# A change to a kernel

A Trainium2 kernel in raw Bass. Each change is traced through the code before it is run; then its result is given, and at the end why.

## The inputs

The reference program's inputs, by name, type and shape:

~~~text
L0_attn_x: float32 [8, 512, 256]
L0_attn_ln_w: float32 [256]
L0_attn_ln_b: float32 [256]
L0_attn_Wq: float32 [256, 256]
L0_attn_Wk: float32 [256, 256]
L0_attn_Wv: float32 [256, 512]
L0_attn_Wg: float32 [256, 512]
L0_attn_g_norm_w: float32 [128]
L0_attn_Wo: float32 [512, 256]
L0_ffn_wqkv: float32 [2, 256, 1536]
L0_ffn_q_scale: float32 [2, 64]
L0_ffn_k_scale: float32 [2, 64]
L0_ffn_wo: float32 [2, 512, 256]
L0_ffn_ln_g: float32 [2, 256]
L0_ffn_ln_b: float32 [2, 256]
L0_ffn_w1: float32 [2, 256, 1364]
L0_ffn_b1: float32 [2, 1364]
L0_ffn_w2: float32 [2, 682, 256]
L0_ffn_b2: float32 [2, 256]
L1_attn_W_DQ: float32 [256, 64]
L1_attn_W_UQ: float32 [64, 256]
L1_attn_W_QR: float32 [64, 128]
L1_attn_W_DKV: float32 [256, 64]
L1_attn_W_UK: float32 [64, 256]
L1_attn_W_UV: float32 [64, 256]
L1_attn_W_KR: float32 [256, 8]
L1_attn_W_O: float32 [256, 256]
L1_ffn_gate_w: float32 [256, 8]
L1_ffn_w1: float32 [8, 256, 1024]
L1_ffn_w2: float32 [8, 1024, 256]
~~~

## The kernel

This version passes the check below. Parts that the changes do not touch are left out, as marked.

~~~python
import concourse.bass as bass
from concourse import mybir
from contextlib import ExitStack
import numpy as np
F32 = mybir.dt.float32
BF16 = mybir.dt.bfloat16
I32 = mybir.dt.int32
ALU = mybir.AluOpType
ACT = mybir.ActivationFunctionType
AX = mybir.AxisListType
P = 128
B, T, D = 8, 512, 256
NT = T // P
DC = D // P
# ... lines 15 to 17 left out
DEPTH, HEADS, DH, WINDOW = 2, 8, 64, 128
INNER = HEADS * DH
HID = 682
HCH = 120
NHC = 6
HSZ = [min(HCH, HID - HCH * c) for c in range(NHC)]
# ... lines 24 to 26 left out
SQ24 = float(np.sqrt(np.float32(LDH + LDR)))
E, F = 8, 1024
# ... lines 29 to 37 stand in the diff
        for t in range(NT):
            j += ([("xT", t + 1)] if t + 1 < NT else []) + [("v", t)]
# ... lines 40 to 91 left out
    at, cols, firsts, before = 0, [], [], []
# ... lines 93 to 102 left out
def build(nc, I, O):
    x_d = I["x"].rearrange("b (t p) c -> b p t c", p=P)
    out_d = O.rearrange("b (t p) c -> (b t) p c", p=P)
    scratch = lambda n, s, dt=F32: nc.dram_tensor(n, s, dt, kind="Internal").ap()
    S = {
        "cur": scratch("cur_s", [B, P, NT, D]),
# ... lines 109 to 124 stand in the diff
    colsA, beforeA = ring(act_jobs(l))
    colsD, beforeD = ring(dve_jobs(l))
    ctx = ExitStack()
    with ctx:
        def sb(name, shape, dt=F32):
            return ctx.enter_context(nc.sbuf_tensor(f"L{l}_{name}", shape, dt))
        def sem(name):
            return ctx.enter_context(nc.semaphore(f"L{l}_{name}"))
# ... lines 133 to 142 left out
        for n, shape in (second if l else first) + both + layer:
# ... lines 144 to 146 left out
        St = sb("St", [P, NT, 2, DH])
        ident = sb("ident", [P, P])
        identb = sb("identb", [P, P], BF16)
        tri = sb("tri", [P, P])
# ... lines 151 to 157 stand in the diff
        z = sb("z", [P, NT, D])
        zT = sb("zT", [P, DC, T])
# ... lines 160 to 192 left out
        hT = qkT.rearrange("p c n -> p (c n)")[:, 0:NHC * T].rearrange("p (c n) -> p c n", c=NHC)
# ... lines 194 to 207 left out
        if l:
            Vaug = sb("Vaug", [P, NT, LH, 32])
            iota8 = sb("iota8", [P, NT, E])
# ... lines 211 to 217 stand in the diff
            rows_i = sb("rows_i", [P, 2 * NT], I32)
            zero_in = sem("zero_in")
        attn = z
        attnT = zT
        s2 = s_tm
# ... lines 223 to 234 left out
        loaded = sem("loaded")
# ... lines 236 to 239 left out
        def bsem(name):
            s = sem(name)
            per_batch.append(s)
            return s
        x_in = bsem("x_in")
# ... lines 245 to 249 left out
        v_step = bsem("v_step")
# ... lines 251 to 262 left out
        stores = bsem("stores")
        arrive = bsem("arrive")
        p_const = sem("p_const")
        go = {e: sem("go_" + e) for e in ("pe", "act", "dve", "pool")}
        if l == 0:
            var_first = sem("var_first")
            rstd_first = sem("rstd_first")
# ... lines 270 to 274 left out
        else:
# ... lines 276 to 278 left out
            kpad = bsem("kpad")
            lexp = bsem("lexp")
# ... lines 281 to 286 stand in the diff
        others = [n for n in W if n not in names]
        @block.sync
        def _(sp):
            for n in names:
                sp.dma_start(W[n][:], source[n]).then_inc(loaded, 16)
            if l:
                sp.dma_start(cin[:], S["cur"][0]).then_inc(loaded, 16)
            else:
                sp.dma_start(x_tm[:], x_d[0]).then_inc(loaded, 16)
            for n in others:
                sp.dma_start(W[n][:], source[n]).then_inc(loaded_rest, 16)
# ... lines 298 to 303 stand in the diff
                    sp.dma_start(s_tm[:], S["s"][b]).then_inc(x_in, 16)
                else:
                    sp.wait_ge(norm, NT)
                    sp.dma_start(x_tm[:], x_d[following]).then_inc(next_in, 16)
                for t in range(NT):
                    sp.wait_ge(outD, DJ["wo", t] + 1)
                    sp.dma_start(hB[1:P, t, :], cur[0:P - 1, t, P:D]).then_inc(shifted[t], 16)
                    if t == 0:
                        sp.dma_start(hB[0:1, 0, :], I["zrow"]).then_inc(shifted[t], 16)
                    else:
                        sp.dma_start(hB[0:1, t, :], cur[P - 1:P, t - 1, P:D]).then_inc(shifted[t], 16)
                if l == 0:
                    sp.wait_ge(outD, DJ["w2", NT - 1] + 1)
                    sp.dma_start(S["cur"][b], cur[:]).then_inc(stores, 16)
                    sp.wait_ge(outD, DJ["rout", NT - 1] + 1)
                    sp.dma_start(S["s"][b], s_tm[:]).then_inc(stores, 16)
                    sp.wait_ge(stores, 32)
                else:
# ... lines 322 to 332 stand in the diff
                sp.wait_ge(arrive, 4)
                for s in per_batch:
                    sp.sem_clear(s)
                for g in go.values():
                    sp.sem_inc(g, 1)
            with sp.Fori(0, B - 1) as b:
                batch(b, b + 1)
            batch(B - 1, B - 1)
            if l:
                sp.dma_start(S["count"], counts[:, 0, :]).then_inc(zero_in, 16)
# ... lines 343 to 349 stand in the diff
            def slotA(name):
                k = AJ[name]
                assert k == na[0], (name, k, na[0])
# ... lines 353 to 376 left out
            def latent_attention():
# ... lines 378 to 406 left out
                def values(g):
                    pe.wait_ge(masked, 4 * g + 4)
                    pe.wait_ge(outA, AJ["lv", NT - 1] + 1)
                    ps = slotA(("av", g))
                    for kt, off in enumerate(KEYS):
                        for i in range(4):
                            last = nc.tensor.matmul(ps[32 * i:32 * i + 32, kt * P:T], Vaug[:, kt, 4 * g + i, :],
                                                    Pl[:, g % 2, i, off:off + T - kt * P], start=(kt == 0), stop=(kt == NT - 1))
                    last.then_inc(mmA, 1)
# ... lines 416 to 584 left out
                    project(ps[:, 0:D], lambda c: hT[0:rows[c], c, tile_cols(t)], lambda c: W["w2"][0:rows[c], c, :], NHC).then_inc(mmD, 1)
# ... lines 586 to 613 left out
            def latent_attention():
                for t in range(NT):
                    act.wait_ge(outD, DJ["w2", t] + 1)
                    nc.scalar.activation(z[:, t, :], cur[:, t, :], ACT.Silu).then_inc(fin_silu, 1)
                for t in range(NT):
                    by_channel(("x1T", t), t)
                for t in range(NT):
                    ps = take(("lv", t))
                    nc.scalar.copy(Vaug[:, t, :, 0:LDH], ps[:, 0:D].rearrange("p (h d) -> p h d", h=LH)).then_inc(outA, 1)
                def av(g):
                    ps = take(("av", g))
                    nc.scalar.copy(aT[:, g, :], ps[:, 0:T]).then_inc(outA, 1)
                def pad_keys(g, i):
                    r = slice(32 * i, 32 * i + 32)
                    nc.scalar.copy(Kpad[r, g % 2, i, :], KT[r, g, :]).then_inc(kpad, 1)
                act.wait_ge(outD, DJ["kc", 0] + 1)
                for i in range(4):
                    pad_keys(0, i)
                act.wait_ge(outD, DJ["rt",] + 1)
                nc.scalar.activation(rt[:, 1], rt[:, 0], ACT.Exp).then_inc(a_step, 1)
                for g in range(LG):
                    for i in range(4):
                        act.wait_ge(outD, DJ["sc", 4 * g + i] + 1)
                        ph = Pl[:, g % 2, i, :]
                        nc.scalar.activation(ph, ph, ACT.Exp, scale=1.0 / SQ24).then_inc(lexp, 1)
                        if g < LG - 1:
                            pad_keys(g + 1, i)
                    if g > 0:
                        av(g - 1)
                av(LG - 1)
                for t in range(NT):
                    ps = take(("attnT", t))
                    nc.scalar.copy(attnT[:, :, t * P:(t + 1) * P], ps[:, 0:D].rearrange("p (c n) -> p c n", c=DC)).then_inc(outA, 1)
# ... lines 647 to 722 left out
        def _(pool):
            n = [0]
            def step(ins):
                n[0] += 1
                ins.then_inc(p_const, 1)
                pool.wait_ge(p_const, n[0])
            step(nc.gpsimd.memset(ident[:], 0.0))
            step(nc.gpsimd.affine_select(out=ident[:], in_=ident[:], compare_op=ALU.not_equal, fill=1.0, base=0,
                                         pattern=[[-1, P]], channel_multiplier=1))
            step(nc.gpsimd.tensor_copy(identb[:], ident[:]))
            step(nc.gpsimd.memset(tri[:], 1.0))
            step(nc.gpsimd.affine_select(out=tri[:], in_=tri[:], compare_op=ALU.is_ge, fill=0.0, base=0,
                                         pattern=[[1, P]], channel_multiplier=-1))
            step(nc.gpsimd.memset(maskw[:], 0.0))
            step(nc.gpsimd.affine_select(out=maskw[:, 0, :], in_=maskw[:, 0, :], compare_op=ALU.is_ge, fill=-1e30, base=0,
                                         pattern=[[1, P]], channel_multiplier=-1))
            step(nc.gpsimd.affine_select(out=maskw[:, 1, :], in_=maskw[:, 1, :], compare_op=ALU.is_ge, fill=-1e30, base=0,
                                         pattern=[[-1, P]], channel_multiplier=1))
            step(nc.gpsimd.memset(half[:], -0.5))
            if l:
                for e in range(E):
                    step(nc.gpsimd.memset(iota8[:, :, e:e + 1], float(E - e)))
                    step(nc.gpsimd.memset(region[:, :, e:e + 1], float(e * REG)))
# ... lines 746 to 751 stand in the diff
                step(nc.gpsimd.memset(Vaug[:], 0.0))
                step(nc.gpsimd.memset(Vaug[:, :, :, LDH:LDH + 1], 1.0))
# ... lines 754 to 762 left out
            with pool.Fori(0, B) as b:
# ... lines 764 to 779 left out
                if l:
                    norm_scale(0)
                    norm_scale(1)
                    for g in range(LG):
                        pool.wait_ge(outD, DJ["lq", g] + 1)
                        nc.gpsimd.tensor_tensor(QT[:, g, :], rm1[:, g % 2, :], rm2[:, g % 2, :], ALU.add).then_inc(lq_rdy, 1)
                    for h in range(LH):
                        pool.wait_ge(lexp, h + 1)
                        ph = Pl[:, (h // 4) % 2, h % 4, :]
                        nc.gpsimd.tensor_tensor(ph[:, 0:P], ph[:, 0:P], tri[:], ALU.mult)
                        nc.gpsimd.tensor_tensor(ph[:, 512:640], ph[:, 512:640], tri[:], ALU.mult)
                        pair = ph[:, 896:1152].rearrange("p (a n) -> p a n", a=2)
                        nc.gpsimd.tensor_tensor(pair, pair, tri[:].unsqueeze(1).broadcast_to((P, 2, P)), ALU.mult).then_inc(masked, 1)
# ... lines 793 to 803 stand in the diff
                pool.wait_ge(go["pool"], 1)
                pool.sem_clear(go["pool"])
        @block.vector
        def _(dve):
# ... lines 808 to 814 left out
            def step(ins):
                ns[0] += 1
                ins.then_inc(v_step, 1)
                dve.wait_ge(v_step, ns[0])
# ... lines 819 to 845 left out
            def router_pick(k):
# ... lines 847 to 854 left out
                else:
                    nc.vector.tensor_tensor(rt[:, 3], rt[:, 5], rt[:, 6], ALU.add).then_inc(chosen, 1)
# ... lines 857 to 860 left out
            def router_ranks():
                ps = take(("rank",))
                rank = ps[:, 0:NT * E].rearrange("p (t e) -> p t e", t=NT)
                total = ps[:, NT * E:2 * NT * E].rearrange("p (t e) -> p t e", t=NT)
                for t in range(NT):
                    step(nc.vector.tensor_tensor(counts[:, t + 1], total[:, t], counts[:, t], ALU.add))
                nc.vector.tensor_tensor(rt[:, 1], rank, counts[:, 0:NT], ALU.add).then_inc(outD, 1)
                dve.wait_ge(outD, DJ["rank",] + 1)
            def router_rows():
                step(nc.vector.tensor_tensor(rt[:, 2], rt[:, 1], region[:], ALU.add))
                for k in range(TOPK):
# ... lines 872 to 877 stand in the diff
                if t == 0:
                    dve.wait_ge(x_in, 32)
                dve.wait_ge(fin_silu, t + 1)
                step(nc.vector.tensor_tensor(z[:, t, :], z[:, t, :], s_tm[:, t, :], ALU.mult))
# ... lines 882 to 888 stand in the diff
                for t in range(NT):
                    ln_apply(t, [x_tm[:, t, :]], xn)
# ... lines 891 to 894 left out
                nc.vector.tensor_tensor(rm2[:, 0, :], ps[:, T:2 * T], W["lsin"][:], ALU.mult).then_inc(outD, 1)
# ... lines 896 to 898 left out
                for g in range(LG):
                    ps = take(("kc", g))
                    nc.vector.tensor_tensor(KT[:, g, :], ps[:, 0:T], KrT, ALU.add).then_inc(outD, 1)
# ... lines 902 to 907 left out
                for h in range(LH):
# ... lines 909 to 913 left out
                    ph = Pl[:, g % 2]
                    ps = take(("sa", h))
                    nc.vector.tensor_scalar(ph[:, i, 0:512], ps, 80.0, -80.0, ALU.min, ALU.max).then_inc(outD, 1)
                    ps = take(("sb", h))
                    nc.vector.tensor_scalar(ph[:, i, 512:1024], ps, 80.0, -80.0, ALU.min, ALU.max).then_inc(outD, 1)
                    ps = take(("sc", h))
                    nc.vector.tensor_scalar(ph[:, i, 1024:1280], ps[:, 0:256], 80.0, -80.0, ALU.min, ALU.max).then_inc(outD, 1)
# ... lines 921 to 929 left out
                        router_rows()
# ... lines 931 to 936 stand in the diff
                    nc.vector.tensor_copy(s2[:, t, :], ps[:, 0:D]).then_inc(outD, 1)
            def by_token(g):
                ps = take(("aTM", g))
                pv = ps.rearrange("p (t h d) -> p t h d", t=NT, h=4)
                rg = rd[:, :, 4 * g:4 * g + 4]
                step(nc.vector.reciprocal(rg, pv[:, :, :, LDH]))
                nc.vector.tensor_tensor(attn[:, :, 4 * g * LDH:4 * (g + 1) * LDH].rearrange("p t (h d) -> p t h d", h=4), pv[:, :, :, 0:LDH],
                                        rg.unsqueeze(3).broadcast_to((P, NT, 4, LDH)), ALU.mult).then_inc(outD, 1)
# ... lines 945 to 954 left out
            if l == 0:
                for t in range(NT):
                    nc.vector.bn_stats(stat[:, t, 0, :], x_tm[:, t, :]).then_inc(var_first, 1)
                    dve.wait_ge(var_first, 2 * t + 1)
                    nc.vector.bn_aggr(mv[:, t, :], stat[:, t, 0:1, :]).then_inc(var_first, 1)
# ... lines 960 to 966 stand in the diff
                    dve.wait_ge(rinv_rdy, t + 1)
                    nc.vector.tensor_tensor(heads(qk[:, t, :], 16), heads(qk[:, t, :], 16), per_head(rinv[:, t, :], DH), ALU.mult).then_inc(qk_rdy, 1)
                for t in range(NT):
                    ps = take(("qk", t))
                    pv = ps[:].rearrange("p (a h d) -> p a h d", a=2, h=8)
                    o1 = qk[:, t, :].rearrange("p (a h d) -> p a h d", a=2, h=8)
                    o2 = rot[:, t % 2, :].rearrange("p (a h d) -> p a h d", a=2, h=8)
                    if t >= 2:
                        dve.wait_ge(rinv_rdy, t - 1)
# ... lines 976 to 983 stand in the diff
                    if t:
# ... lines 985 to 996 left out
                if l == 0:
                    for t in range(NT):
                        ps = take(("rqk", t))
                        pv = ps[:, 0:512].rearrange("p (h a d) -> p h a d", h=8, a=2)
                        o1 = rqk[:, t, :].rearrange("p (h a d) -> p h a d", h=8, a=2)
                        o2 = rot[:, t % 2, 0:512].rearrange("p (h a d) -> p h a d", h=8, a=2)
# ... lines 1003 to 1013 left out
                        nc.vector.tensor_reduce(mx[:, u, :], heads(pA[:, colsA[AJ["S", u]]], 4)[:, :, lo:256], AX.X, ALU.max, negate=True).then_inc(mx_rdy, 1)
# ... lines 1015 to 1100 left out
                for t in range(NT):
                    ps = take(("w2", t))
                    nc.vector.tensor_tensor(cur[:, t, :], ps[:, 0:D], cur[:, t, :], ALU.add).then_inc(outD, 1)
# ... lines 1104 to 1110 left out
                if l == 0:
                    for t in range(NT):
# ... lines 1113 to 1135 stand in the diff
        k128 = sb("k128", [P, B * T // P])
        full = sb("full", [P, E, B * T // P])
        tl = sb("tl", [P, E])
        end = sb("end", [P, E + 1])
        jot = sb("jot", [P, NTILES])
        past = sb("past", [P, NTILES, E])
        tmp = sb("tmp", [P, NTILES, E])
        ex = sb("ex", [P, NTILES])
        start = sb("start", [P, NTILES])
# ... lines 1145 to 1183 stand in the diff
            def step(ins):
# ... lines 1185 to 1295 stand in the diff
            def step(ins):
                n[0] += 1
                ins.then_inc(v_step, 1)
                dve.wait_ge(v_step, n[0])
            by_expert = lambda ap: ap.unsqueeze(1).broadcast_to((P, NTILES, E))
            dve.wait_ge(const, 1)
            dve.wait_ge(cl, 16)
            step(nc.vector.tensor_tensor(full[:], cnt[:].unsqueeze(2).broadcast_to((P, E, NK)), k128[:].unsqueeze(1).broadcast_to((P, E, NK)), ALU.is_gt))
            step(nc.vector.tensor_reduce(tl[:], full[:], AX.X, ALU.add))
            step(nc.vector.memset(end[:, 0:1], 0.0))
            for e in range(E):
                step(nc.vector.tensor_tensor(end[:, e + 1:e + 2], end[:, e:e + 1], tl[:, e:e + 1], ALU.add))
            step(nc.vector.tensor_tensor(past[:], jot[:].unsqueeze(2).broadcast_to((P, NTILES, E)), by_expert(end[:, 1:E + 1]), ALU.is_ge))
            step(nc.vector.tensor_reduce(ex[:], past[:], AX.X, ALU.add))
            step(nc.vector.tensor_tensor(tmp[:], past[:], by_expert(tl[:]), ALU.mult))
            step(nc.vector.tensor_reduce(start[:], tmp[:], AX.X, ALU.add))
            step(nc.vector.tensor_tensor(start[:], jot[:], start[:], ALU.subtract))
# ... lines 1313 to 1426 stand in the diff
    ang = (np.arange(T, dtype=f)[:, None] * inv.astype(f)).astype(np.float64)
    gamma = 1.0 - 2.0 ** (-5.0 - np.arange(RH))
# ... lines 1429 to 1439 left out
    base = (hi.astype(np.float64) + 0.4 * DH) / (1.4 * DH)
# ... lines 1441 to 1460 left out
def arrange(a):
    ch = lambda w: np.ascontiguousarray(w.reshape((-1, P) + w.shape[1:]).swapaxes(0, 1))
# ... lines 1463 to 1475 left out
    w2 = np.zeros((HCH, DEPTH, NHC, D), np.float32)
# ... lines 1477 to 1501 left out
    r["w_lWq"] = wq.reshape(LAT, 2, LG, P)
    r["w_lWk"] = wk.reshape(LAT, LG, P)
    r["w_lWkr"] = wkr.reshape(DC, P, 2, P).transpose(1, 2, 0, 3)
# ... lines 1505 to 1512 stand in the diff
    import concourse.bacc as _bacc
    from concourse import mybir as _mybir
# ... lines 1515 to 1518 left out
    ins = {k: nc.dram_tensor(f"in_{k}", v.shape, _mybir.dt.from_np(v.dtype), kind="ExternalInput").ap() for k, v in arrays.items()}
# ... lines 1520 to 1523 left out
~~~

## The check

Each version is built for the chip and then run in the instruction-level simulator with its race detector on. The run must end, and the outputs must be finite and agree with the reference within bounds. A version can fail by a data race, a semaphore race, a deadlock, NaN or inf, wrong values, a read of memory that it has not written, or a refusal by the build. The simulator fills memory that was never written with NaN and refuses most reads of bytes that still belong to an earlier tile.

## Change 1, to the kernel above

~~~diff
--- before.py
+++ after.py
@@ -29,9 +29,10 @@
 FC = F // P
 TOPK = 2
 REG = B * T + P
-NTILES = (B * T * TOPK + E * (P - 1)) // P + 1
-UNROLL = 18
-assert NTILES % UNROLL == 0
+NTILES = (B * T * TOPK + E * (P - 1)) // P
+RW = D + 2
+NW = 3
+NX = 4
 def act_jobs(l):
     if l == 0:
         j = [("xT", 0)]
@@ -109,16 +110,13 @@
         "s": scratch("s_s", [B, P, NT, D]),
         "x1": scratch("x1_s", [B, P, NT, D]),
         "s2": scratch("s2_s", [B, P, NT, D]),
-        "route": scratch("route_s", [B, P, 4, NT]),
         "count": scratch("count_s", [P, E]),
-        "rows": scratch("rows_s", [E * REG + P, D]),
-        "tile": scratch("tile_s", [P, 3, E]),
-        "y": scratch("y_s", [NTILES * P, D]),
+        "rows": scratch("rows_s", [E * REG + P, RW]),
+        "acc": scratch("acc_s", [B * T + P, D]),
     }
     block_layer(nc, I, 0, x_d, S)
     block_layer(nc, I, 1, x_d, S)
-    block_moe(nc, I, S)
-    block_out(nc, S, out_d)
+    block_moe(nc, I, S, out_d)
 def block_layer(nc, I, l, x_d, S):
     AJ = {n: i for i, n in enumerate(act_jobs(l))}
     DJ = {n: i for i, n in enumerate(dve_jobs(l))}
@@ -151,7 +149,7 @@
         maskw = sb("maskw", [P, 2, P], BF16)
         half = sb("half", [P, 16])
         x_tm = sb("x_tm", [P, NT, D])
-        xn = sb("xn", [P, NT, D])
+        xn = sb("xn", [P, NT, RW if l else D])
         cur = sb("cur", [P, NT, D])
         curT = sb("curT", [P, DC, T + 1])
         hB = sb("hB", [P, NT, P])
@@ -211,7 +209,8 @@
             region = sb("region", [P, NT, E])
             before = sb("before", [P, P])
             ones = sb("ones", [P, P])
-            zrows = sb("zrows", [P, D])
+            zrows = sb("zrows", [P, RW])
+            token = sb("token", [P, NT])
             counts = sb("counts", [P, NT + 1, E])
             counts_i = sb("counts_i", [P, E], I32)
             route = sb("route", [P, 4, NT])
@@ -281,6 +280,8 @@
             masked = bsem("masked")
             chosen = bsem("chosen")
             rows_rdy = bsem("rows_rdy")
+            weight_rdy = bsem("weight_rdy")
+            first_out = sem("first_out")
             scattered = sem("scattered")
         block = ctx.enter_context(nc.Block())
         names = [n for n in W if n in ("wqkv", "fC", "fS", "qks", "rWo", "rgn")]
@@ -298,6 +299,8 @@
             sp.wait_ge(const_v, 1)
             if l:
                 sp.dma_start(S["rows"][E * REG:E * REG + P, :], zrows[:]).then_inc(zero_in, 16)
+                sp.dma_start(S["acc"][0:B * T, :].rearrange("(p n) c -> p n c", p=P), zrows[:, 0:D].unsqueeze(1).broadcast_to((P, B * T // P, D))).then_inc(zero_in, 16)
+                sp.dma_start(S["acc"][B * T:B * T + P, :], zrows[:, 0:D]).then_inc(zero_in, 16)
             def batch(b, following):
                 if l:
                     sp.dma_start(x_tm[:], x_d[b]).then_inc(x_in, 16)
@@ -322,11 +325,9 @@
                     sp.dma_start(cin[:], S["cur"][following]).then_inc(next_in, 16)
                     sp.wait_ge(x1_rdy, NT)
                     sp.dma_start(S["x1"][b], x_tm[:]).then_inc(stores, 16)
-                    sp.wait_ge(rows_rdy, 1)
-                    sp.dma_start(S["route"][b], route[:]).then_inc(stores, 16)
                     sp.wait_ge(outD, DJ["lo", NT - 1] + 1)
                     sp.dma_start(S["s2"][b], s2[:]).then_inc(stores, 16)
-                    sp.wait_ge(stores, 16 * 3)
+                    sp.wait_ge(stores, 16 * 2)
                 sp.wait_ge(next_in, 16)
                 if l:
                     sp.wait_ge(x_in, 32)
@@ -343,7 +344,7 @@
                 for e in range(E):
                     end = sp.value_load(counts_i[0:1, e:e + 1], min_val=0, max_val=B * T)
                     sp.dma_start(S["rows"][bass.ds(end + e * REG, P), :], zrows[:]).then_inc(zero_in, 16)
-                sp.wait_ge(zero_in, 16 * (E + 2))
+                sp.wait_ge(zero_in, 16 * (E + 4))
         @block.tensor
         def _(pe):
             na, nd = [0], [0]
@@ -746,6 +747,8 @@
                 step(nc.gpsimd.memset(Kpad, 0.0))
                 step(nc.gpsimd.memset(ones[:], 1.0))
                 step(nc.gpsimd.memset(zrows[:], 0.0))
+                step(nc.gpsimd.iota(zrows[:, D + 1:D + 2].bitcast(I32), [[0, 1]], base=B * T, channel_multiplier=1))
+                step(nc.gpsimd.iota(token[:], [[P, NT]], base=0, channel_multiplier=1, allow_small_or_imprecise_dtypes=True))
                 step(nc.gpsimd.memset(counts[:], 0.0))
                 step(nc.gpsimd.affine_select(out=before[:], in_=ones[:], compare_op=ALU.is_ge, fill=0.0, base=-1,
                                              pattern=[[1, P]], channel_multiplier=-1))
@@ -793,11 +796,13 @@
                         if h % 4 == 3 and h // 4 >= 2:
                             pool.wait_ge(rows_rdy, 1)
                             k = h // 4 - 2
+                            pool.wait_ge(weight_rdy, k + 1)
                             for t in range(NT):
                                 nc.gpsimd.indirect_dma_start(out=S["rows"], out_offset=bass.IndirectOffsetOnAxis(ap=rows_i[:, k * NT + t:k * NT + t + 1], axis=0),
-                                                             in_=xn[:, t, :], in_offset=None).then_inc(scattered, 16)
+                                                             in_=xn[:, t, :], in_offset=None).then_inc(scattered if k else first_out, 16)
                     pool.wait_ge(masked, LH)
-                    pool.wait_ge(scattered, b * (16 * TOPK * NT) + 16 * TOPK * NT)
+                    pool.wait_ge(first_out, b * (16 * NT) + 16 * NT)
+                    pool.wait_ge(scattered, b * (16 * NT) + 16 * NT)
                 else:
                     pool.wait_ge(rstd, 3)
                 pool.sem_inc(arrive, 1)
@@ -872,6 +877,9 @@
                     step(nc.vector.tensor_tensor(rt[:, 4], rt[:, 2], rt[:, 5 + k], ALU.mult))
                     step(nc.vector.tensor_reduce(route[:, k, :], rt[:, 4], AX.X, ALU.add))
                 nc.vector.tensor_copy(rows_i[:], route[:, 0:2, :].rearrange("p k t -> p (k t)")).then_inc(rows_rdy, 1)
+                nc.vector.tensor_copy(xn[:, :, D + 1:D + 2].bitcast(I32), token[:].unsqueeze(2))
+                nc.vector.tensor_copy(xn[:, :, D:D + 1], route[:, 2, :].unsqueeze(2)).then_inc(weight_rdy, 1)
+                step(nc.vector.tensor_scalar(token[:], token[:], float(T), None, ALU.add))
                 step(nc.vector.tensor_copy(counts[:, 0], counts[:, NT]))
                 step(nc.vector.tensor_copy(counts_i[:], counts[:, 0]))
             def gated_sum(t):
@@ -882,7 +890,7 @@
                 nc.vector.tensor_tensor(x_tm[:, t, :], x_tm[:, t, :], z[:, t, :], ALU.add).then_inc(x1_rdy, 1)
                 dve.wait_ge(x1_rdy, t + 1)
                 ln_stats(t, [x_tm[:, t, :]])
-            def latent_attention():
+            def latent_attention(batch):
                 gated_sum(NT - 1)
                 ln_variances()
                 dve.wait_ge(rstd, 2)
@@ -931,6 +939,8 @@
                     if i == 3 and g >= 2:
                         by_token(g - 2)
                 by_token(LG - 2)
+                dve.wait_ge(first_out, batch * (16 * NT) + 16 * NT)
+                nc.vector.tensor_copy(xn[:, :, D:D + 1], route[:, 3, :].unsqueeze(2)).then_inc(weight_rdy, 1)
                 by_token(LG - 1)
                 for t in range(NT):
                     ps = take(("lo", t))
@@ -960,7 +970,7 @@
                     dve.wait_ge(var_first, 2 * t + 2)
                 nc.vector.tensor_scalar(ve[:], mv[:, :, 1], EPS, None, ALU.add).then_inc(var_first, 1)
                 dve.wait_ge(rstd_first, 1)
-            with dve.Fori(0, B):
+            with dve.Fori(0, B) as b:
                 for t in range(0 if l else NT):
                     ln_apply(t, [x_tm[:, t, :]], xn)
                 def scale_qk(t):
@@ -976,8 +986,8 @@
                     dve.wait_ge(squares, t + 1)
                     nc.vector.tensor_tensor(o1, pv, Ct[:, t].unsqueeze(2).broadcast_to((P, 2, 8, DH)), ALU.mult)
                     for s in range(2):
-                        a, b = slice(32 * s, 32 * s + 32), slice(32 * (1 - s), 32 * (1 - s) + 32)
-                        nc.vector.tensor_tensor(o2[:, :, :, a], pv[:, :, :, b], St[:, t, :, a].unsqueeze(2).broadcast_to((P, 2, 8, 32)), ALU.mult)
+                        to, of = slice(32 * s, 32 * s + 32), slice(32 * (1 - s), 32 * (1 - s) + 32)
+                        nc.vector.tensor_tensor(o2[:, :, :, to], pv[:, :, :, of], St[:, t, :, to].unsqueeze(2).broadcast_to((P, 2, 8, 32)), ALU.mult)
                     nc.vector.tensor_reduce(ssq[:, t, :], heads(sq[:, t % 2, :], 16), AX.X, ALU.add).then_inc(outD, 1)
                     dve.wait_ge(outD, DJ["qk", t] + 1)
                     nc.vector.tensor_scalar(ssq[:, t, :], ssq[:, t, :], 1e-24, None, ALU.max).then_inc(ssq_rdy, 1)
@@ -1113,23 +1123,22 @@
                         ps = take(("rout", t))
                         nc.vector.tensor_tensor(s_tm[:, t, :], ps[:, 0:D], xn[:, t, :], ALU.add).then_inc(outD, 1)
                 if l:
-                    latent_attention()
+                    latent_attention(b)
                 dve.sem_inc(arrive, 1)
                 dve.wait_ge(go["dve"], 1)
                 dve.sem_clear(go["dve"])
-def block_moe(nc, I, S):
+def block_moe(nc, I, S, out_d):
     ctx = ExitStack()
     with ctx:
         def sb(name, shape, dt=F32):
             return ctx.enter_context(nc.sbuf_tensor("m_" + name, shape, dt))
         def sem(name):
             return ctx.enter_context(nc.semaphore("m_" + name))
-        w1 = sb("w1", [P, E, DC, F])
-        w2 = sb("w2", [P, E, FC, D])
+        w1 = sb("w1", [P, NW, DC * F])
+        w2 = sb("w2", [P, NW, FC * D])
         ident = sb("ident", [P, P])
-        xin = sb("xin", [P, UNROLL, D])
-        xT = sb("xT", [P, 2, DC, P])
-        h = sb("h", [P, 2, F])
+        xin = sb("xin", [P, NX, RW])
+        xT = sb("xT", [P, 2, DC * P])
         hT = sb("hT", [P, 2, F])
         y = sb("y", [P, 2, D])
         cnt = sb("cnt", [P, E])
@@ -1145,39 +1154,38 @@
         row = sb("row", [P, 2, NTILES])
         ex_i = sb("ex_i", [P, NTILES], I32)
         row_i = sb("row_i", [P, NTILES], I32)
-        shift = sb("shift", [P, 3, E])
+        x1 = sb("x1", [P, B, NT * D])
+        s2 = sb("s2", [P, B, NT * D])
+        acc = [sb(f"acc{i}", [P, NT, D]) for i in range(2)]
         ph = [ctx.enter_context(nc.psum_tensor(f"m_ph{i}", [P, F], F32)) for i in range(2)]
-        pt = ctx.enter_context(nc.psum_tensor("m_pt", [P, F], F32))
-        px = ctx.enter_context(nc.psum_tensor("m_px", [P, 512], F32))
-        py = ctx.enter_context(nc.psum_tensor("m_py", [P, 512], F32))
-        wl = [sem(f"wl{e}") for e in range(E)]
-        ready = sem("ready")
+        px = [ctx.enter_context(nc.psum_tensor(f"m_px{i}", [P, 512], F32)) for i in range(2)]
+        py = [ctx.enter_context(nc.psum_tensor(f"m_py{i}", [P, 512], F32)) for i in range(2)]
+        w1_in = [sem(f"w1_in{i}") for i in range(NW)]
+        w2_in = [sem(f"w2_in{i}") for i in range(NW)]
+        x_in = [sem(f"x_in{i}") for i in range(NX)]
         cl = sem("cl")
         const = sem("const")
         p_const = sem("p_const")
         v_step = sem("v_step")
         table = sem("table")
-        t_out = sem("t_out")
-        per_loop = []
-        def bsem(name):
-            s = sem(name)
-            per_loop.append(s)
-            return s
-        xl = [bsem(f"xl{u}") for u in range(UNROLL)]
-        seen = bsem("seen")
-        xt = bsem("xt")
-        xtc = bsem("xtc")
-        up = bsem("up")
-        gel = bsem("gel")
-        tr = bsem("tr")
-        trc = bsem("trc")
-        dn = bsem("dn")
-        yc = bsem("yc")
-        st = [bsem(f"st{i}") for i in range(2)]
-        arrive = bsem("arrive")
-        go = {e: sem("go_" + e) for e in ("pe", "act", "dve")}
+        xt = sem("xt")
+        xtc = sem("xtc")
+        half_up = sem("half_up")
+        up = sem("up")
+        gel = sem("gel")
+        dn = sem("dn")
+        yc = sem("yc")
+        scattered = sem("scattered")
+        kept_in = sem("kept_in")
+        acc_in = [sem(f"acc_in{i}") for i in range(2)]
+        silu = sem("silu")
+        gated = sem("gated")
+        total = sem("total")
+        stored = sem("stored")
         block = ctx.enter_context(nc.Block())
         NK = B * T // P
+        out_v = out_d.rearrange("(b t) p c -> b p t c", t=NT)
+        acc_v = S["acc"][0:B * T, :].rearrange("(b t p) c -> b p t c", t=NT, p=P)
         @block.gpsimd
         def _(pool):
             n = [0]
@@ -1185,111 +1193,109 @@
                 n[0] += 1
                 ins.then_inc(p_const, 1)
                 pool.wait_ge(p_const, n[0])
+            step(nc.gpsimd.iota(k128[:], [[P, NK]], base=0, channel_multiplier=0, allow_small_or_imprecise_dtypes=True))
+            step(nc.gpsimd.iota(jot[:], [[1, NTILES]], base=0, channel_multiplier=0, allow_small_or_imprecise_dtypes=True))
             step(nc.gpsimd.memset(ident[:], 0.0))
-            step(nc.gpsimd.affine_select(out=ident[:], in_=ident[:], compare_op=ALU.not_equal, fill=1.0, base=0,
-                                         pattern=[[-1, P]], channel_multiplier=1))
-            step(nc.gpsimd.iota(k128[:], [[P, NK]], base=0, channel_multiplier=0, allow_small_or_imprecise_dtypes=True))
-            step(nc.gpsimd.iota(shift[:, 1], [[REG, E]], base=0, channel_multiplier=0, allow_small_or_imprecise_dtypes=True))
-            nc.gpsimd.iota(jot[:], [[1, NTILES]], base=0, channel_multiplier=0, allow_small_or_imprecise_dtypes=True).then_inc(const, 1)
-            for e in range(E):
-                pool.wait_ge(wl[e], 32)
-                pool.sem_inc(ready, 1)
+            nc.gpsimd.affine_select(out=ident[:], in_=ident[:], compare_op=ALU.not_equal, fill=1.0, base=0,
+                                    pattern=[[-1, P]], channel_multiplier=1).then_inc(const, 1)
+            for u in range(NTILES):
+                pool.wait_ge(yc, u + 1)
+                if u >= 1:
+                    pool.wait_ge(scattered, 16 * u)
+                nc.gpsimd.indirect_dma_start(out=S["acc"], out_offset=bass.IndirectOffsetOnAxis(ap=xin[:, u % NX, D + 1:D + 2].bitcast(I32), axis=0),
+                                             in_=y[:, u % 2, :], in_offset=None, compute_op=ALU.add).then_inc(scattered, 16)
+            for b in range(B):
+                pool.wait_ge(gated, b + 1)
+                nc.gpsimd.tensor_tensor(x1[:, b, :], x1[:, b, :], s2[:, b, :], ALU.add).then_inc(total, 1)
         @block.sync
         def _(sp):
             sp.dma_start(cnt[:], S["count"]).then_inc(cl, 16)
-            sp.dma_start(w1[:, 0], I["m_w1"][0]).then_inc(wl[0], 16)
-            sp.dma_start(w2[:, 0], I["m_w2"][0]).then_inc(wl[0], 16)
             sp.wait_ge(table, 1)
-            sp.dma_start(S["tile"], shift[:]).then_inc(t_out, 16)
-            with sp.Fori(0, NTILES // UNROLL) as it:
-                for u in range(UNROLL):
-                    r = sp.value_load(row_i[0:1, bass.ds(it * UNROLL + u, 1)], min_val=0, max_val=E * REG)
-                    sp.dma_start(xin[:, u, :], S["rows"][bass.ds(r, P), :]).then_inc(xl[u], 16)
-                for u in range(UNROLL):
-                    sp.wait_ge(yc, u + 1)
-                    sp.dma_start(S["y"][bass.ds((it * UNROLL + u) * P, P), :], y[:, u % 2, :]).then_inc(st[u % 2], 16)
-                for i in range(2):
-                    sp.wait_ge(st[i], 16 * UNROLL // 2)
-                sp.wait_ge(arrive, 3)
-                for s in per_loop:
-                    sp.sem_clear(s)
-                for g in go.values():
-                    sp.sem_inc(g, 1)
-            sp.wait_ge(t_out, 16)
+            def fetch(u):
+                e = sp.value_load(ex_i[0:1, u:u + 1], min_val=0, max_val=E - 1)
+                if u >= NW:
+                    sp.wait_ge(up, u - NW + 1)
+                sp.dma_start(w1[:, u % NW, :], I["m_w1"][bass.ds(e * P, P), :]).then_inc(w1_in[u % NW], 16)
+                r = sp.value_load(row_i[0:1, u:u + 1], min_val=0, max_val=E * REG)
+                if u >= NX:
+                    sp.wait_ge(scattered, 16 * (u - NX + 1))
+                sp.dma_start(xin[:, u % NX, :], S["rows"][bass.ds(r, P), :]).then_inc(x_in[u % NX], 16)
+                if u >= NW:
+                    sp.wait_ge(dn, u - NW + 1)
+                sp.dma_start(w2[:, u % NW, :], I["m_w2"][bass.ds(e * P, P), :]).then_inc(w2_in[u % NW], 16)
+            for u in range(NTILES):
+                fetch(u)
+                if u >= 8 and u % 4 == 0 and u // 4 - 2 < B:
+                    b = u // 4 - 2
+                    sp.dma_start(x1[:, b, :], S["x1"][b].rearrange("p t c -> p (t c)")).then_inc(kept_in, 16)
+                    sp.dma_start(s2[:, b, :], S["s2"][b].rearrange("p t c -> p (t c)")).then_inc(kept_in, 16)
+            sp.wait_ge(scattered, 16 * NTILES)
+            for b in range(B):
+                if b >= 2:
+                    sp.wait_ge(gated, b - 1)
+                sp.dma_start(acc[b % 2][:], acc_v[b]).then_inc(acc_in[b % 2], 16)
+                if b >= 3:
+                    sp.wait_ge(total, b - 2)
+                    sp.dma_start(out_v[b - 3], x1[:, b - 3, :].rearrange("p (t c) -> p t c", t=NT)).then_inc(stored, 16)
+            for b in range(B - 3, B):
+                sp.wait_ge(total, b + 1)
+                sp.dma_start(out_v[b], x1[:, b, :].rearrange("p (t c) -> p t c", t=NT)).then_inc(stored, 16)
+            sp.wait_ge(stored, 16 * B)
         @block.tensor
         def _(pe):
             pe.wait_ge(const, 1)
-            pe.wait_ge(table, 1)
-            with pe.Fori(0, NTILES // UNROLL) as it:
-                e = [None] * UNROLL
-                def transpose_x(u):
-                    pe.wait_ge(xl[u], 16)
-                    if u >= 1:
-                        pe.wait_ge(xtc, u)
-                    for c in range(DC):
-                        last = nc.tensor.transpose(px[:, c * P:(c + 1) * P], xin[:, u, c * P:(c + 1) * P], ident[:])
-                    last.then_inc(xt, 1)
-                transpose_x(0)
-                for u in range(UNROLL + 2):
-                    if u < UNROLL:
-                        e[u] = pe.value_load(ex_i[0:1, bass.ds(it * UNROLL + u, 1)], min_val=0, max_val=E - 1)
-                        pe.wait_ge(ready, e[u] + 1)
-                        pe.sem_inc(seen, 1)
-                        pe.wait_ge(xtc, u + 1)
-                        if u >= 2:
-                            pe.wait_ge(gel, u - 1)
+            def transpose_x(u):
+                pe.wait_ge(x_in[u % NX], 16 * (u // NX + 1))
+                if u >= 2:
+                    pe.wait_ge(xtc, u - 1)
+                for c in range(DC):
+                    last = nc.tensor.transpose(px[u % 2][:, c * P:(c + 1) * P], xin[:, u % NX, c * P:(c + 1) * P], ident[:])
+                last.then_inc(xt, 1)
+            transpose_x(0)
+            for u in range(NTILES + 1):
+                if u < NTILES:
+                    pe.wait_ge(w1_in[u % NW], 16 * (u // NW + 1))
+                    pe.wait_ge(xtc, u + 1)
+                    if u >= 2:
+                        pe.wait_ge(gel, 2 * (u - 1))
+                    for f in range(FC):
                         for c in range(DC):
-                            for n in range(2):
-                                last = nc.tensor.matmul(ph[u % 2][:, n * 512:(n + 1) * 512], xT[:, u % 2, c, :],
-                                                        w1[:, bass.ds(e[u], 1), c, n * 512:(n + 1) * 512],
-                                                        start=(c == 0), stop=(c == DC - 1))
-                        last.then_inc(up, 1)
-                    if u + 1 < UNROLL:
-                        transpose_x(u + 1)
-                    if 1 <= u <= UNROLL:
-                        w = u - 1
-                        pe.wait_ge(gel, w + 1)
-                        if w >= 1:
-                            pe.wait_ge(trc, w)
-                        for c in range(FC):
-                            last = nc.tensor.transpose(pt[:, c * P:(c + 1) * P], h[:, w % 2, c * P:(c + 1) * P], ident[:])
-                        last.then_inc(tr, 1)
-                    if u >= 2:
-                        w = u - 2
-                        pe.wait_ge(trc, w + 1)
-                        if w >= 1:
-                            pe.wait_ge(yc, w)
-                        for c in range(FC):
-                            last = nc.tensor.matmul(py[:, 0:D], hT[:, w % 2, c * P:(c + 1) * P], w2[:, bass.ds(e[w], 1), c, :],
-                                                    start=(c == 0), stop=(c == FC - 1))
-                        last.then_inc(dn, 1)
-                pe.sem_inc(arrive, 1)
-                pe.wait_ge(go["pe"], 1)
-                pe.sem_clear(go["pe"])
+                            last = nc.tensor.matmul(ph[u % 2][:, f * P:(f + 1) * P], w1[:, u % NW, c * F + f * P:c * F + (f + 1) * P],
+                                                    xT[:, u % 2, c * P:(c + 1) * P], start=(c == 0), stop=(c == DC - 1))
+                        if f == FC // 2 - 1:
+                            last.then_inc(half_up, 1)
+                    last.then_inc(up, 1)
+                if u + 1 < NTILES:
+                    transpose_x(u + 1)
+                if u >= 1:
+                    w = u - 1
+                    pe.wait_ge(w2_in[w % NW], 16 * (w // NW + 1))
+                    pe.wait_ge(gel, 2 * (w + 1))
+                    if w >= 2:
+                        pe.wait_ge(yc, w - 1)
+                    for f in range(FC):
+                        last = nc.tensor.matmul(py[w % 2][:, 0:D], hT[:, w % 2, f * P:(f + 1) * P], w2[:, w % NW, f * D:(f + 1) * D],
+                                                start=(f == 0), stop=(f == FC - 1))
+                    last.then_inc(dn, 1)
         @block.scalar
         def _(act):
-            for u in range(UNROLL):
-                act.wait_ge(xl[u], 16)
-            for e in range(1, E):
-                act.dma_start(w1[:, e], I["m_w1"][e]).then_inc(wl[e], 16)
-                act.dma_start(w2[:, e], I["m_w2"][e]).then_inc(wl[e], 16)
-            with act.Fori(0, NTILES // UNROLL):
-                for u in range(UNROLL + 2):
-                    if u < UNROLL:
-                        act.wait_ge(up, u + 1)
-                        if u >= 2:
-                            act.wait_ge(tr, u - 1)
-                        nc.scalar.activation(h[:, u % 2, :], ph[u % 2][:], ACT.Gelu).then_inc(gel, 1)
+            for u in range(NTILES + 1):
+                if u < NTILES:
                     if u >= 2:
-                        w = u - 2
-                        act.wait_ge(dn, w + 1)
-                        if w >= 2:
-                            act.wait_ge(st[w % 2], 16 * (w // 2))
-                        nc.scalar.copy(y[:, w % 2, :], py[:, 0:D]).then_inc(yc, 1)
-                act.wait_ge(yc, UNROLL)
-                act.sem_inc(arrive, 1)
-                act.wait_ge(go["act"], 1)
-                act.sem_clear(go["act"])
+                        act.wait_ge(dn, u - 1)
+                    act.wait_ge(half_up, u + 1)
+                    nc.scalar.activation(hT[:, u % 2, 0:512], ph[u % 2][:, 0:512], ACT.Gelu).then_inc(gel, 1)
+                    act.wait_ge(up, u + 1)
+                    nc.scalar.activation(hT[:, u % 2, 512:F], ph[u % 2][:, 512:F], ACT.Gelu).then_inc(gel, 1)
+                if u >= 1:
+                    w = u - 1
+                    act.wait_ge(dn, w + 1)
+                    if w >= 2:
+                        act.wait_ge(scattered, 16 * (w - 1))
+                    nc.scalar.activation(y[:, w % 2, :], py[w % 2][:, 0:D], ACT.Copy, scale=xin[:, w % NX, D:D + 1]).then_inc(yc, 1)
+            for b in range(B):
+                act.wait_ge(acc_in[b % 2], 16 * (b // 2 + 1))
+                nc.scalar.activation(acc[b % 2][:], acc[b % 2][:], ACT.Silu).then_inc(silu, 1)
         @block.vector
         def _(dve):
             n = [0]
@@ -1313,114 +1319,16 @@
             step(nc.vector.tensor_scalar(row[:, 0], ex[:], float(REG), None, ALU.mult))
             step(nc.vector.scalar_tensor_tensor(out=row[:, 1], in0=start[:], scalar=float(P), in1=row[:, 0], op0=ALU.mult, op1=ALU.add))
             step(nc.vector.tensor_scalar(row_i[:], row[:, 1], float(E * REG), None, ALU.min))
-            step(nc.vector.tensor_scalar(ex_i[:], ex[:], float(E - 1), None, ALU.min))
-            step(nc.vector.tensor_scalar(shift[:, 2], end[:, 0:E], float(P), None, ALU.mult))
-            nc.vector.tensor_tensor(shift[:, 0], shift[:, 2], shift[:, 1], ALU.subtract).then_inc(table, 1)
-            with dve.Fori(0, NTILES // UNROLL):
-                for u in range(UNROLL + 1):
-                    if u < UNROLL:
-                        dve.wait_ge(xt, u + 1)
-                        if u >= 2:
-                            dve.wait_ge(up, u - 1)
-                        nc.vector.tensor_copy(xT[:, u % 2, :, :].rearrange("p c n -> p (c n)"), px[:, 0:D]).then_inc(xtc, 1)
-                    if u >= 1:
-                        w = u - 1
-                        dve.wait_ge(tr, w + 1)
-                        if w >= 2:
-                            dve.wait_ge(dn, w - 1)
-                        nc.vector.tensor_copy(hT[:, w % 2, :], pt[:]).then_inc(trc, 1)
-                dve.wait_ge(trc, UNROLL)
-                dve.sem_inc(arrive, 1)
-                dve.wait_ge(go["dve"], 1)
-                dve.sem_clear(go["dve"])
-def block_out(nc, S, out_d):
-    ctx = ExitStack()
-    with ctx:
-        def sb(name, shape, dt=F32):
-            return ctx.enter_context(nc.sbuf_tensor("o_" + name, shape, dt))
-        def sem(name):
-            return ctx.enter_context(nc.semaphore("o_" + name))
-        NB = 2
-        yk = [sb(f"y{b}", [P, TOPK, NT, D]) for b in range(B)]
-        s = [sb(f"s{i}", [P, NT, D]) for i in range(NB)]
-        x = [sb(f"x{i}", [P, NT, D]) for i in range(NB)]
-        gated = [sb(f"g{i}", [P, NT, D]) for i in range(NB)]
-        shift = sb("shift", [P, 3, E])
-        route = sb("route", [P, B, 4, NT])
-        rows = sb("rows", [P, B, 2 * NT])
-        over = sb("over", [P, B, 2 * NT])
-        step_e = sb("step_e", [P, E])
-        rows_i = sb("rows_i", [P, B, 2 * NT], I32)
-        fetched = [sem(f"in{b}") for b in range(B)]
-        gathered = [sem(f"gath{b}") for b in range(B)]
-        tables_in = sem("tables_in")
-        v_step = sem("v_step")
-        rows_rdy = sem("rows_rdy")
-        mixed = sem("mixed")
-        gate = sem("gate")
-        sums = sem("sum")
-        stored = [sem(f"st{i}") for i in range(NB)]
-        block = ctx.enter_context(nc.Block())
-        out_v = out_d.rearrange("(b t) p c -> b p t c", t=NT)
-        @block.sync
-        def _(sp):
-            sp.dma_start(shift[:], S["tile"]).then_inc(tables_in, 16)
-            sp.dma_start(route[:], S["route"].rearrange("b p k t -> p b k t")).then_inc(tables_in, 16)
-            for b in range(B + NB):
-                if b >= NB:
-                    sp.wait_ge(sums, b - NB + 1)
-                    sp.dma_start(out_v[b - NB], x[b % NB][:]).then_inc(stored[b % NB], 16)
-                if b < B:
-                    if b >= NB:
-                        sp.wait_ge(stored[b % NB], 16 * (b // NB))
-                    sp.dma_start(s[b % NB][:], S["s2"][b]).then_inc(fetched[b], 16)
-                    sp.dma_start(x[b % NB][:], S["x1"][b]).then_inc(fetched[b], 16)
-            for i in range(NB):
-                sp.wait_ge(stored[i], 16 * B // NB)
-        @block.gpsimd
-        def _(pool):
-            pool.wait_ge(rows_rdy, 1)
+            nc.vector.tensor_scalar(ex_i[:], ex[:], float(E - 1), None, ALU.min).then_inc(table, 1)
+            for u in range(NTILES):
+                dve.wait_ge(xt, u + 1)
+                if u >= 2:
+                    dve.wait_ge(up, u - 1)
+                nc.vector.tensor_copy(xT[:, u % 2, :], px[u % 2][:, 0:D]).then_inc(xtc, 1)
+            dve.wait_ge(kept_in, 32 * B)
             for b in range(B):
-                for k in range(TOPK):
-                    for t in range(NT):
-                        nc.gpsimd.indirect_dma_start(out=yk[b][:, k, t, :], out_offset=None, in_=S["y"],
-                                                     in_offset=bass.IndirectOffsetOnAxis(ap=rows_i[:, b, k * NT + t:k * NT + t + 1], axis=0))\
-                            .then_inc(gathered[b], 16)
-        @block.scalar
-        def _(act):
-            for b in range(B):
-                act.wait_ge(mixed, b + 1)
-                nc.scalar.activation(gated[b % NB][:], yk[b][:, 0], ACT.Silu).then_inc(gate, 1)
-        @block.vector
-        def _(dve):
-            n = [0]
-            def step(ins):
-                n[0] += 1
-                ins.then_inc(v_step, 1)
-                dve.wait_ge(v_step, n[0])
-            dve.wait_ge(tables_in, 32)
-            step(nc.vector.tensor_tensor(step_e[:, 1:E], shift[:, 0, 1:E], shift[:, 0, 0:E - 1], ALU.subtract))
-            step(nc.vector.tensor_scalar(rows[:], route[:, :, 0:2, :].rearrange("p b k t -> p b (k t)"), shift[:, 0, 0:1], None, ALU.add))
-            for e in range(1, E):
-                step(nc.vector.tensor_scalar(over[:], route[:, :, 0:2, :].rearrange("p b k t -> p b (k t)"), float(e * REG), step_e[:, e:e + 1], ALU.is_ge, ALU.mult))
-                step(nc.vector.tensor_tensor(rows[:], rows[:], over[:], ALU.add))
-            nc.vector.tensor_copy(rows_i[:], rows[:]).then_inc(rows_rdy, 1)
-            def mix(b):
-                dve.wait_ge(gathered[b], 16 * TOPK * NT)
-                for t in range(NT):
-                    step(nc.vector.tensor_scalar(yk[b][:, 0, t, :], yk[b][:, 0, t, :], route[:, b, 2, t:t + 1], None, ALU.mult))
-                for t in range(NT):
-                    last = nc.vector.scalar_tensor_tensor(out=yk[b][:, 0, t, :], in0=yk[b][:, 1, t, :], scalar=route[:, b, 3, t:t + 1], in1=yk[b][:, 0, t, :],
-                                                          op0=ALU.mult, op1=ALU.add)
-                last.then_inc(mixed, 1)
-            mix(0)
-            for b in range(B):
-                if b + 1 < B:
-                    mix(b + 1)
-                dve.wait_ge(gate, b + 1)
-                dve.wait_ge(fetched[b], 32)
-                step(nc.vector.tensor_tensor(gated[b % NB][:], gated[b % NB][:], s[b % NB][:], ALU.mult))
-                nc.vector.tensor_tensor(x[b % NB][:], x[b % NB][:], gated[b % NB][:], ALU.add).then_inc(sums, 1)
+                dve.wait_ge(silu, b + 1)
+                nc.vector.tensor_tensor(s2[:, b, :], s2[:, b, :], acc[b % 2][:].rearrange("p t c -> p (t c)"), ALU.mult).then_inc(gated, 1)
 def tables():
     f = np.float32
     inv = 1.0 / 10000.0 ** (np.arange(0, RDK, 2, dtype=np.float64) / RDK)
@@ -1505,8 +1413,8 @@
     r["w_lWv"] = a["L1_attn_W_UV"]
     r["w_lWo"] = ch(a["L1_attn_W_O"])
     r["w_gw"] = ch(a["L1_ffn_gate_w"])
-    r["m_w1"] = np.stack([ch(w) for w in a["L1_ffn_w1"]], 0)
-    r["m_w2"] = np.stack([ch(w) for w in a["L1_ffn_w2"]], 0)
+    r["m_w1"] = np.concatenate([ch(w).reshape(P, DC * F) for w in a["L1_ffn_w1"]], 0)
+    r["m_w2"] = np.concatenate([ch(w).reshape(P, FC * D) for w in a["L1_ffn_w2"]], 0)
     return r
 def kernel(**inputs):
     import numpy as _np
~~~

### Trace

1. Hunks in order.
   - Constants: NTILES loses its +1, UNROLL goes, and RW=258, NW=3, NX=4 arrive.
   - Scratch: `rows` widens to RW, `acc` [B*T+P, D] is new, and `route`, `tile`, `y` go. `block_out` is merged into `block_moe`.
   - Layer 1: `xn` and `zrows` become RW wide. `token`, `weight_rdy` (per batch) and `first_out` (not per batch) are new.
   - Sync: two zeroing DMAs of `acc`, the route store removed (`stores` 48 to 32), `zero_in` to E+4.
   - Pool: two iotas, a `weight_rdy` wait, scatters split over `first_out` and `scattered`.
   - Vector: token and weight columns written, a second weight copy, loop index `b`, slices renamed `to`, `of`.
   - MoE: unrolled over NTILES with streamed weights, PSUM ph 2x2 banks, px 2, py 2, a scatter-add, then the output tail.
   - Host: weights concatenated along rows.

2. NTILES = (8192 + 1016)//128 = 9208//128 = 71. The sum of ceil(c_e/128) is at most floor(9208/128) = 71, so 71 tiles hold every routing. Unused tiles get ex = 8, a row clamped to E*REG, and an expert clamped to 7. They read the row block written by `S["rows"][E*REG:E*REG + P, :], zrows[:]`. Nothing unwritten is fetched there.

3. Are pad rows safe? `zrows[:, D + 1:D + 2].bitcast(I32)` holds 4096+p, and the weight column is 0 from the memset. At the end, 128 zrows land at `end + e * REG`, covering the ragged tail of at most 127 rows. A tile's pad indices are consecutive from 4096, hence distinct. Its real tokens are distinct because one expert receives a token once. The Trainium skill's page on DMA says repeated indices in one indirect accumulate lose additions; no index repeats inside a tile.

4. `zero_in` count: one rows fill, two acc fills, E pads and one count store make E+4 = 12, which is `16 * (E + 4)`. Destinations are disjoint: acc 0..4095 as P x 32 x 256 and acc 4096..4223. The source is a broadcast, which is a legal repeat. The wait closes before the layer block ends.

5. Does removing the route store lose a wait? It took away `sp.wait_ge(rows_rdy, 1)` on sync. Pool still waits `rows_rdy` and then arrives; vector increments it before arriving; sync clears after `arrive` 4. The clear is ordered. `stores` now takes two DMAs, 32.

6. New columns of `xn`. Vector writes token ids (float to int32 copy), then the first weight with `weight_rdy` 1. In-order execution on that engine puts both before pool's `pool.wait_ge(weight_rdy, k + 1)` at h=11. The step on `token` comes after its read and adds T=512 for the next batch. Batch 0 gives p + 128t, batch 7 gives 3584 + that, matching `(b t p) c`. Route's weight rows are written in left-out lines.

7. Second weight: can it overwrite a row still being read, or deadlock? Vector waits `first_out` = 64(b+1), all four k=0 scatters, before the copy and `weight_rdy` 2. Pool needs 2 only at h=15, after issuing mask h=15. by_token(2) precedes the vector wait, and av(2) follows exps of g=3, which need vector score copies already issued. The first scatter needs `rows_rdy` and `weight_rdy` 1, both produced inside the head loop. No cycle. For batch 0 the targets are 64 and 64; for batch 7, 512 and 512. Pool waits both totals before arriving, so no later batch's increments can fill an earlier wait.

8. Is `b` intact at `latent_attention(b)`? The old `a, b = slice` would have clobbered it; it is renamed. Lines 985 to 996 and 1015 to 1100 are left out, so another rebinding there is unseen.

9. Width of `xn`: `ln_apply(t, [x_tm[:, t, :]], xn)` passes the whole tensor, now 258 wide. The body is left out; if it wrote `[:, t, :]`, shapes 258 and 256 would clash. It takes a list of sources, which allows slicing by source width, but that is unseen. Printed scatters use `in_=xn[:, t, :]`, 258 against the RW rows, consistent. The wait on pool constants before sync reads `zrows` is also in left-out lines; the new steps stand between existing memsets (`zrows`, `counts`) whose consumers already depend on them.

10. MoE space: w1 24576 and w2 24576 bytes, x1 and s2 32768 each, hT 8192, acc 8192, xin 4128, and small tables: about 145 KiB, far under 208. PSUM: 4 + 2 + 2 = 8 banks, exactly full.

11. Fetch slots. w1: u=3 waits `up` 1 (tile 0). xin: u=4 waits `scattered` 16, tile 0's scatter, which follows the transpose, the ACT scale read and the index read. w2: u=3 waits `dn` 1. For u=70 the values are `up` 68, `scattered` 1072, `dn` 68. Each slot semaphore has one DMA in flight, since its reuse wait implies PE passed the earlier one. PE counts are 16*(u//NW+1) and 16*(u//NX+1).

12. Could sync's serial order deadlock? PE iteration u needs x(u+1) before down(u-1). Fetch(u+1) needs up of tile u-2 and scatter of tile u-3; fetch(u) needs dn of u-3. Tile u-3's down runs in PE iteration u-2, and y and the scatter follow from ACT and pool alone. No loop closes.

13. Compute. ph: tile u waits `gel` 2(u-1), both halves of tile u-2. At `half_up` f=0..3 are complete in bank 0, while PE goes on in bank 1; ACT reads `[:, 0:512]`, bank 0 only, so no collision. Each f group closes before the next start in its bank, so cleared bits harm no open sum. Orientation: w1 block as stationary by xT gives F on partitions, tokens free; hT then serves as stationary against w2, giving tokens by D.

14. Other reuse: xT waits `up` u-1, px waits `xtc` u-1, hT waits `dn` u-1, py waits `yc` w-1, y waits `scattered` 16(w-1); all name tile minus two. ACT iteration 70 and the extra trip 71 drain tile 70. Scale is a [P,1] SBUF operand, which the Trainium skill's ScalarE page allows.

15. Scatter-add: pool waits `scattered` 16u before issuing u, so one accumulate is in flight, which meets the DMA page's warning about accumulates on the same bytes. Int indices move as raw bits by DMA.

16. Tail: kept loads occur at u=8..36, b=0..7, 256 in `kept_in`. Sync waits 16*71 before reading acc. acc reload at b=2 waits `gated` 1. Pool adds x1 and s2 after `gated`, and vector saw `kept_in`. Stores 0..4 in the loop, 5..7 after, 128 in `stored`. The result is x1 + s2*silu(acc), the old formula. Host layout `[e*P:(e+1)*P]` matches `bass.ds(e * P, P)`.

17. Weighing: no printed line shows a fault. The riskiest new access is the second weight written into `xn` between scatters, closed by `dve.wait_ge(first_out, batch * (16 * NT) + 16 * NT)`. What remains is the unseen width handling in `ln_apply`, which would be a build refusal. The forecast is that the version passes.

Verdict before the run: it passes the check (chance of passing: 78 in 100).

### Result

The version passed the check. It also gave the right result on a Trainium2 chip.

## Why change 1 passed

A near version failed with a data race:

~~~text
RaceCondition: Single-core race (core 0)
READ(m_acc0) without proper synchronization with prior op WRITE(m_acc0) that updates m_acc_in0 to 32, but this READ only waited on m_acc_in0 >= 16. The prior op is SDMA packets on HWDGE queue of SP (qSPDynamicHW) engines 0,1,2,3,4,5,6,7,8,9,10,11,12,13,14,15 (#473 on engine 0).
Prior Instruction I-6297 :  SP DMACopy wait:S[m_silu]>=1 out=[dt.float32@m_acc0_set:[[1024, 128], [256, 4], [1, 256]]] in=[dt.float32@acc_s_set+262144:[[256, 128], [32768, 4], [1, 256]]] queue=qSPDynamicHW mode=Copy oob_is_err=True cce_op=AluOpType.bypass single_packet=False ant_dge_precooked=True  update:S[m_acc_in0]+=16
[cut]
~~~

From that version to this one:

~~~diff
--- before.py
+++ after.py
@@ -1233,5 +1233,5 @@
             for b in range(B):
                 if b >= 2:
-                    sp.wait_ge(silu, b - 1)
+                    sp.wait_ge(gated, b - 1)
                 sp.dma_start(acc[b % 2][:], acc_v[b]).then_inc(acc_in[b % 2], 16)
                 if b >= 3:
@@ -1296,6 +1296,4 @@
             for b in range(B):
                 act.wait_ge(acc_in[b % 2], 16 * (b // 2 + 1))
-                if b >= 2:
-                    act.wait_ge(gated, b - 1)
                 nc.scalar.activation(acc[b % 2][:], acc[b % 2][:], ACT.Silu).then_inc(silu, 1)
         @block.vector
~~~

The easiest break is the tail that reuses two `acc` buffers for eight batches. Three engines touch a slot: the SP queue loads it, ACT applies Silu in place, and Vector multiplies it into `s2`. Vector is last, so a reload must wait for Vector. `sp.wait_ge(gated, b - 1)` does so: at b=2 it needs `gated` 1, which the multiply of batch 0 raises. ACT needs no `gated` wait of its own, because its wait `16 * (b // 2 + 1)` is 32 at b=2, and the load that brings 32 was issued after `gated` 1.

The near version waited on `silu` at the reload and put `gated` on ACT. Its message shows the result: the load with `wait:S[m_silu]>=1`, source offset 262144 = 2 × 131072 (batch 2), moves `m_acc_in0` to 32 while a read of `m_acc0` is covered only by 16. The reader's own line is cut from the message, but the code leaves only Vector's batch 0 multiply: the reads of `m_acc0` covered by 16 alone are those of batch 0, and ACT's batch 0 read precedes `silu` 1, on which the load waits. ACT's `gated` wait came too late, after the load had been issued.

The deciding rule comes from code and message: a reload waits for the slot's last reader.

The trace in hindsight. The forecast was right. Step 16 decided it: "acc reload at b=2 waits `gated` 1", the exact line the near version lacks. It gave the line one short sentence, and step 17 named the second weight in `xn` as riskiest, which has its own `first_out` wait. The recounts agree: 71 tiles, `up` 68, `scattered` 1072, `dn` 68, `kept_in` 256, `stored` 128.

Steps 8 and 9 rested on left-out lines, as step 9 did for the wait before `zrows` is read; step 7 also leans on left-out PE order. The pass settles that `ln_apply` accepts the 258-wide `xn`, that `b` survives, and that the head loop does not hang.

To carry over. When a change rotates a buffer through a load, an in-place pass on one engine and a read on another, check that the reload itself waits for the last reader; a later wait on the middle engine does not hold back the load.
